# A change to a kernel

A Trainium2 kernel in raw Bass. Each change is traced through the code before it is run; then its result is given, and at the end why.

## The inputs

From the reference program:

~~~python
kernel_name = 'mk_conv_attn_hybrid_d4_conv_nchw128_r4_6cc230'
~~~

The reference program's inputs, by name, type and shape:

~~~text
x: float32 [32, 32, 16, 16]
L0_conv_g: float32 [32]
L0_conv_w_qkv: float32 [384, 32]
L0_conv_mem_kv: float32 [2, 4, 32, 4]
L0_conv_w_out: float32 [32, 128]
L0_conv_b_out: float32 [32]
L1_conv_weight_comp: float32 [32, 169]
L1_conv_kpe: float32 [1, 1, 51, 51]
L2_attn_v_matrix: float32 [4, 8, 1, 32, 32]
L2_attn_q_matrix: float32 [4, 8, 1, 32, 32]
L2_ffn_router_w: float32 [32, 8]
L2_ffn_router_b: float32 [8]
L2_ffn_expert_w: float32 [8, 32, 32]
L2_ffn_expert_b: float32 [8, 32]
L3_attn_Wq: float32 [32, 32]
L3_attn_bq: float32 [32]
L3_attn_Wk: float32 [32, 32]
L3_attn_bk: float32 [32]
L3_attn_Wv: float32 [32, 32]
L3_attn_bv: float32 [32]
L3_attn_Wu: float32 [32, 64]
L3_attn_bu: float32 [64]
L3_attn_pos_w: float32 [1023]
L3_attn_ln_gamma: float32 [64]
L3_attn_ln_beta: float32 [64]
L3_attn_Wf: float32 [64, 32]
L3_attn_bf: float32 [32]
L3_ffn_ffn_w1: float32 [33, 19, 32, 128]
L3_ffn_ffn_b1: float32 [33, 19, 128]
L3_ffn_ffn_w2: float32 [33, 19, 128, 32]
L3_ffn_ffn_b2: float32 [33, 19, 32]
L3_ffn_wq: float32 [33, 19, 32, 32]
L3_ffn_wk: float32 [33, 19, 32, 32]
L3_ffn_wv: float32 [33, 19, 32, 32]
L3_ffn_wo: float32 [33, 19, 32, 32]
L3_ffn_attn_mask: bool [33, 19]
L3_ffn_ffn_mask: bool [33, 19]
~~~

## The kernel

This version passes the check below. Parts that the changes do not touch are left out, as marked.

~~~python
import concourse.bass as bass
import numpy as np
from concourse import mybir
from contextlib import ExitStack
F32 = mybir.dt.float32
BF16 = mybir.dt.bfloat16
I32 = mybir.dt.int32
ALU = mybir.AluOpType
ACT = mybir.ActivationFunctionType
AXX = mybir.AxisListType.X
B, C, H, W = 32, 32, 16, 16
N = H * W
J, G = 4, 8
S = N // 128
COLS = G * N
CH = 512
NCH = COLS // CH
QN = 4
NQ = N // QN
HEADS, DH = 4, 32
MEM = 4
KS, CONV_P = 51, 13
R = H - 1
CLASSES = 9
# ... lines 25 to 27 left out
E = 8
AH, AHD = 4, 8
NB, NOPS, HID = 33, 19, 128
EARLY = 128 + 2 * 23 * W + 384 + C + MEM + 128 + B + 2 + CONV_P ** 2
LASTING = 3 * 128 + AH * 32 + 32 + E + J + E + 2 * C + 9 + 7 * 128 + J * E + NOPS + NB + 1
EPS_GN, EPS_T, EPS_A = 1e-5, 1e-5, 1e-3
class Mem:
    pass
def gather_squares(pe, m, bank, sq, g, first, final):
    for q in range(QN):
# ... lines 38 to 57 stand in the diff
    n = len(parts)
    mean_ready = sem(name + "_mean_ready")
    centred = sem(name + "_centred")
# ... lines 61 to 63 left out
    inverted = sem(name + "_inverted")
    spread = sem(name + "_spread")
    scaled = sem(name + "_scaled")
    shifted = sem(name + "_shifted")
    ps = m.ps
# ... lines 69 to 71 left out
    def run_pe(pe):
# ... lines 73 to 78 left out
        for k in range(NCH):
            pe.wait_ge(squared, n * (k + 1))
            for g in (2 * k, 2 * k + 1):
# ... lines 82 to 88 stand in the diff
            dve.wait_ge(mean_ready, k + 1)
            if ready:
                ready(dve, k)
            for i in range(n):
# ... lines 93 to 100 stand in the diff
    def run_act(act):
        for k in range(NCH):
            for i in range(n):
# ... lines 104 to 106 left out
        act.activation(m.rstd[:, NQ:2 * NQ], ps[:, NCH, 0:NQ], ACT.Sqrt, bias=eps,
# ... lines 108 to 115 left out
    norm = Mem()
    norm.pe, norm.dve, norm.act, norm.done = run_pe, run_dve, run_act, scaled
    norm.shifted = shifted
    return norm
def instance_norm(nc, m, sem, name, src, dst, src_loaded, beside_sp, first_act=None, beside_pool=None, then_act=None):
# ... lines 121 to 124 left out
    done = sem(name + "_done")
    with nc.Block() as block:
        @block.vector
        def _(dve):
# ... lines 129 to 136 left out
            dve.reciprocal(m.inv8[:, :], m.std8[:, :]).then_inc(inv, 1)
            dve.wait_ge(inv, 1)
            for g in range(G):
                c = slice(g * N, (g + 1) * N)
                dve.tensor_scalar(dst[:, c], src[:, c], m.bag[:, 2 * g:2 * g + 1], m.inv8[:, g:g + 1],
                                  ALU.subtract, ALU.mult).then_inc(done, 1)
# ... lines 143 to 157 left out
def linear_attention(nc, m, sem):
    ps = m.ps
# ... lines 160 to 162 left out
    xn = m.tmpA
    squared = sem("la_squared")
    norm2_ready = sem("la_norm2_ready")
# ... lines 166 to 171 stand in the diff
    wvq_made = sem("la_wvq_made")
    classes = sem("la_classes")
    kmax_ready = sem("la_kmax_ready")
# ... lines 175 to 212 left out
    def tile(t, u):
        g, s = divmod(u, S)
        return t[:, :, :].rearrange("p (j g) n -> p j g n", j=J)[:, :, g, s * 128:(s + 1) * 128]
    def by_head(t):
        return t.rearrange("p (j h) -> p j h", j=J)
    with nc.Block() as block:
        @block.tensor
        def _(pe):
            for k in range(NCH):
                pe.wait_ge(squared, k + 1)
# ... lines 223 to 229 stand in the diff
            def project(w):
                p, u = order[w]
                j, g = unit(u)
                rows = slice(32 * j, 32 * j + 32)
                bank_free(pe, w)
                if p == "k":
                    mm = pe.matmul(ps[:, w % 4, :], m.wqkv[rows, 128:256], xn[rows, g * N:(g + 2) * N],
# ... lines 237 to 262 left out
            for w in range(3 * UN + LAG):
# ... lines 264 to 267 left out
                if w == UN + 5:
                    pe.wait_ge(memexp_done, 1)
                    pe.wait_ge(kt_copied, UN)
                    pe.transpose(ps[:, 4, 0:128], m.em[:, :], m.ident[:, :]).then_inc(memt_ready, 1)
# ... lines 272 to 306 left out
        def _(dve):
            own = sem("la_dve")
            dve.tensor_reduce(m.small[:, 0:1], m.memk[:, :], AXX, ALU.max).then_inc(memmax_ready, 1)
            dve.tensor_scalar(m.gs[:, :], m.gcol[:, :], float(C) ** 0.5, None, ALU.mult).then_inc(own, 1)
            dve.wait_ge(own, 1)
            dve.tensor_scalar(m.wqkv[:, :], m.wqkv[:, :], m.gs[:, 0:1], None, ALU.mult).then_inc(w_scaled, 1)
# ... lines 313 to 322 stand in the diff
            for u in range(UN):
                j, g = unit(u)
                b = j * G + g
# ... lines 326 to 332 left out
            dve.tensor_tensor(m.em[:, :].rearrange("p (b m) -> p b m", m=MEM),
                              m.memk[:, None, :].broadcast_to([128, B, MEM]),
                              m.knegmax[:, :, None].broadcast_to([128, B, MEM]), ALU.add).then_inc(memshift_done, 1)
            def normalise(u):
# ... lines 337 to 339 left out
                dve.tensor_reduce(by_head(m.qsum[:, st]), q, AXX, ALU.add).then_inc(qsum_ready, 1)
                dve.wait_ge(qsum_ready, u + 1)
                dve.reciprocal(m.qinv[:, st], m.qsum[:, st]).then_inc(qinv_ready, 1)
# ... lines 343 to 355 left out
            dve.tensor_reduce(m.memsum[:, :], m.em[:, :].rearrange("p (b m) -> p b m", m=MEM), AXX,
                              ALU.add).then_inc(memsum, 1)
            dve.wait_ge(memsum, 1)
            dve.wait_ge(kexp_done, 2 * UN)
            dve.tensor_tensor(m.ksum[:, :], m.ksum[:, :], m.memsum[:, :], ALU.add).then_inc(memsum, 1)
            dve.wait_ge(memsum, 2)
            dve.reciprocal(m.ksum[:, :], m.ksum[:, :]).then_inc(memsum, 1)
# ... lines 363 to 365 left out
            for q in range(B // 4):
                dve.wait_ge(ctx_ready, q + 1)
                dve.tensor_tensor(m.ct[:, 4 * q:4 * q + 4, :], ps[:, q % 4, :].rearrange("p (b d) -> p b d", b=4),
                                  m.blkone[:, None, :].broadcast_to([128, 4, 128]), ALU.mult).then_inc(ctx_copied, 1)
            dve.wait_ge(memsum, 4)
            dve.wait_ge(w2_ready, 1)
            dve.tensor_tensor(m.w2[:, :, :], ps[:, 4:6, :].rearrange("p a (b c) -> p (a b) c", c=C),
                              m.ksum[:, :, None].broadcast_to([128, B, C]), ALU.mult).then_inc(w2_scaled, 1)
            for k in range(NCH):
                c = slice(k * CH, (k + 1) * CH)
                dve.wait_ge(out_ready, k + 1)
                dve.scalar_tensor_tensor(m.x[:, c], ps[:, k, :], m.bout[:, 0:1], m.x[:, c],
                                         ALU.add, ALU.add).then_inc(added, 1)
        @block.scalar
        def _(act):
# ... lines 381 to 384 left out
            act.activation(m.rstd[:, NQ:2 * NQ], ps[:, 4, 0:NQ], ACT.Sqrt).then_inc(norm_ready, 1)
            def copy_transposed(p, u):
                j, g = unit(u)
                b = j * G + g
                if p == 0:
                    act.wait_ge(kt_ready, u + 1)
                    act.activation(ekt[:, b:b + 2, :].rearrange("p b n -> p (b n)"), ps[:, 4 + u % 4, :],
                                   ACT.Copy).then_inc(kt_copied, 1)
                else:
                    act.wait_ge(qt_ready, u + 1)
                    act.activation(tile(qf, u), ps[:, 4 + u % 4, :].rearrange("p (j n) -> p j n", j=J),
                                   ACT.Copy).then_inc(qt_copied, 1)
# ... lines 397 to 408 left out
            for u in range(UN + 4):
                if u < UN:
# ... lines 411 to 413 left out
                    act.activation(tile(vt, u), ps[:, (UN + 2 * u + 1) % 4, :].rearrange("p (j n) -> p j n", j=J),
                                   ACT.Copy).then_inc(v_copied, 1)
                if u == 2:
                    act.wait_ge(memt_ready, 1)
                    act.activation(m.emt[:, :], ps[:, 4, 0:128], ACT.Copy).then_inc(memt_copied, 1)
# ... lines 419 to 421 left out
        def _(sp):
            sp.wait_ge(classes, CLASSES)
            sp.dma_start(m.scratch_w, m.wclass[:, :, :]).then_inc(m.classes_stored, 16)
# ... lines 425 to 432 left out
        def _(pool):
# ... lines 434 to 440 left out
            for q, (lo, hi) in enumerate(CLASS_SPANS):
                n = hi - lo + 1
                pool.tensor_copy(m.wclass[:, :, R - hi:R - lo + 1],
                                 wc[:, CLASS0:CLASS0 + CLASSES, CLASS0 + q:CLASS0 + q + 1]
                                 .broadcast_to([C, CLASSES, n])).then_inc(classes, 1)
            pool.tensor_tensor(m.memv_b[:, :, :], m.memv[:, None, :].broadcast_to([128, B, 128]),
                               m.memmask[:, :, None].broadcast_to([128, B, 128]), ALU.mult).then_inc(memv_masked, 1)
            for u in range(UN):
                q = tile(qt, u).rearrange("p j (h d) -> p j h d", h=HEADS)
                pool.wait_ge(qinv_ready, u + 1)
                pool.tensor_tensor(q, q, by_head(m.qinv[:, 16 * u:16 * u + 16]).unsqueeze(3)
                                   .broadcast_to([128, J, HEADS, DH]), ALU.mult).then_inc(qnorm_done, 1)
def peripheral_convolution(nc, m, sem, d):
    ps = m.ps
    zt = m.tmpA
    T = m.big
# ... lines 457 to 471 left out
    with nc.Block() as block:
# ... lines 473 to 525 left out
        def _(act):
            for q in range(NCH):
                act.wait_ge(yt_ready, q + 1)
                act.activation(zt[:, :].rearrange("p (s g x) -> p g s x", s=S, g=G)[:, 2 * q:2 * q + 2],
                               ps[:, q, :].rearrange("p (g s x) -> p g s x", g=2, s=S),
                               ACT.Copy).then_inc(yt_copied, 1)
            for w in range(0, NT, 2):
                y, s = divmod(w, S)
                act.wait_ge(t_ready, w + 1)
                act.activation(T[:, s, y, :], ps[:, w % 4, :], ACT.Copy).then_inc(t_copied_a, 1)
            for ci in range(C // 4):
                act.wait_ge(out_ready, ci + 1)
                act.activation(m.co[:, ci, :], ps[:, (4 + ci) % 8, 0:N],
                               ACT.Copy).then_inc(out_copied, 1)
        @block.vector
        def _(dve):
            dve.wait_ge(turned, 1)
            dve.tensor_copy(m.kmat[:, :, :].rearrange("p s n -> p (s n)"), ps[:, 4, :]).then_inc(turned_copied, 1)
            for w in range(1, NT, 2):
                y, s = divmod(w, S)
                dve.wait_ge(t_ready, w + 1)
                dve.tensor_copy(T[:, s, y, :], ps[:, w % 4, :]).then_inc(t_copied_v, 1)
# ... lines 548 to 551 left out
            for k in range(NCH):
                c = slice(k * CH, (k + 1) * CH)
                dve.tensor_tensor(m.x[:, c], m.x[:, c], m.tmpB[:, c], ALU.add).then_inc(added, 1)
def linear_transformer(nc, m, sem):
    ps = m.ps
    zt = m.tmpA
    HALVES = range(2)
    GH = G // 2
    def pair(name):
        return [sem(f"lt_{name}_{hf}") for hf in HALVES]
    zt_ready = sem("lt_zt_ready")
    zt_copied = sem("lt_zt_copied")
# ... lines 564 to 584 left out
    def bank_rg(hf):
        return ps[:, 5 + 2 * hf, 0:GH * 32]
    def by_batch(t):
        return t.rearrange("p (g d) -> p g d", g=GH)
    def spread(dve, dst, src):
        return dve.tensor_tensor(dst.rearrange("p g (j c) -> p g j c", j=J),
                                 src.unsqueeze(2).broadcast_to([128, GH, J, 32]),
                                 m.blkone[:, :].rearrange("p (j c) -> p j c", j=J).unsqueeze(1)
                                 .broadcast_to([128, GH, J, 32]), ALU.mult)
    norm = token_norm(m, sem, "ln1", [m.x], [m.z], EPS_T, m.blkmean)
    with nc.Block() as block:
        @block.tensor
# ... lines 597 to 610 stand in the diff
                                   zt[:, t * 128:(t + 1) * 128], zt[:, t * 128:(t + 1) * 128],
                                   start=(s == 0), stop=(s == S - 1))
                if g % GH == GH - 1:
                    mm.then_inc(g_ready[g // GH], 1)
            for L in range(LAYERS):
                for hf in HALVES:
                    pe.wait_ge(g_masked[hf], L + 1)
                    for g in range(GH * hf, GH * hf + GH):
# ... lines 619 to 622 left out
                for hf in HALVES:
                    pe.wait_ge(p_copied[hf], GH // 2 * (L + 1))
# ... lines 625 to 661 left out
        def _(dve):
            norm.dve(dve)
            for hf in HALVES:
                dve.wait_ge(g_ready[hf], 1)
                dve.tensor_tensor(half(gbd, hf), by_batch(ps[:, 5 + 2 * hf, :]),
                                  m.blkone[:, None, :].broadcast_to([128, GH, 128]), ALU.mult).then_inc(g_masked[hf], 1)
            for L in range(LAYERS):
                for hf in HALVES:
# ... lines 670 to 672 left out
                    dve.scalar_tensor_tensor(half(m.amat, hf), by_batch(bank_mw(hf)), 1.0 / (N * ZHEADS),
                                             m.ident32[:, None, :].broadcast_to([128, GH, 32]),
                                             ALU.mult, ALU.add).then_inc(a_made[hf], 1)
                    dve.wait_ge(a_made[hf], L + 1)
                    spread(dve, half(abd, hf), half(m.amat, hf)).then_inc(abd_made[hf], 1)
                if L < LAYERS - 1:
                    for hf in HALVES:
                        dve.wait_ge(g_ready[hf], L + 2)
                        spread(dve, half(gbd, hf), by_batch(bank_rg(hf))).then_inc(g_masked[hf], 1)
            for hf in HALVES:
                dve.wait_ge(wt_copied[hf], LAYERS)
                spread(dve, half(abd, hf), half(m.wt, hf)).then_inc(wbd_made[hf], 1)
# ... lines 685 to 687 left out
            for k in range(NCH):
                c = slice(k * CH, (k + 1) * CH)
                dve.wait_ge(out_ready, k + 1)
                dve.tensor_tensor(m.x[:, c], m.x[:, c], ps[:, (2, 3, 4, 6)[k], :], ALU.add).then_inc(added, 1)
        @block.scalar
        def _(act):
# ... lines 694 to 700 stand in the diff
                    act.wait_ge(p_ready[hf], NCH // 2 * L + q % (NCH // 2) + 1)
                    act.activation(m.pmat[:, 2 * q:2 * q + 2, :].rearrange("p g d -> p (g d)"), ps[:, q, :],
                                   ACT.Copy).then_inc(p_copied[hf], 1)
                for hf in HALVES:
                    if L < LAYERS - 1:
                        act.wait_ge(r_ready[hf], L + 1)
                        act.activation(half(m.rmat, hf), by_batch(bank_rg(hf)), ACT.Copy).then_inc(r_copied[hf], 1)
                    act.wait_ge(wt_ready[hf], L + 1)
                    act.activation(half(m.wt, hf), by_batch(bank_mw(hf)), ACT.Copy).then_inc(wt_copied[hf], 1)
def mixture_of_experts(nc, m, sem):
    ps = m.ps
# ... lines 712 to 727 left out
    def lots(t):
        return t.rearrange("p (t e) -> p t e", e=E)
    norm = token_norm(m, sem, "ln2", [m.x], [m.z], EPS_T, m.blkmean)
    with nc.Block() as block:
        @block.tensor
        def _(pe):
# ... lines 734 to 741 stand in the diff
            gt_ps = ps[:, 1:3, :].rearrange("p a n -> p (a n)").bitcast(BF16)
            for t in range(G * S):
                mm = pe.transpose(gt_ps[:, t * 128:(t + 1) * 128], m.gparts[:, t, :, :].rearrange("p a e -> p (a e)"),
# ... lines 745 to 772 left out
        def _(sp):
            sp.wait_ge(norm.done, NCH)
# ... lines 775 to 777 left out
        def add(dve, k):
            c = slice(k * CH, (k + 1) * CH)
            dve.wait_ge(out_ready, 2 * (k + 1))
            dve.tensor_tensor(m.x[:, c], m.x[:, c], ps[:, 6 + k % 2, :], ALU.add).then_inc(added, 1)
        @block.vector
        def _(dve):
            norm.dve(dve)
            n = 0
            def step(ins):
                nonlocal n
                ins.then_inc(steps, 1)
                n += 1
                dve.wait_ge(steps, n)
            l, k, one, sel = (lots(t) for t in (m.lg, m.key, m.one1, m.sel2))
# ... lines 792 to 798 stand in the diff
            step(dve.scalar_tensor_tensor(k, l, 0.0, rank, ALU.is_ge, ALU.mult))
            step(dve.tensor_reduce(st[:, 1, :], k, AXX, ALU.max))
            step(dve.tensor_tensor(one, k, st[:, 1, :].unsqueeze(2).broadcast_to(bc), ALU.is_equal))
            step(dve.scalar_tensor_tensor(k, one, -3.0e38, l, ALU.mult, ALU.add))
            step(dve.tensor_reduce(st[:, 3, :], k, AXX, ALU.max))
            step(dve.tensor_tensor(k, k, st[:, 3, :].unsqueeze(2).broadcast_to(bc), ALU.is_ge))
            step(dve.tensor_tensor(k, k, rank, ALU.mult))
            step(dve.tensor_reduce(st[:, 1, :], k, AXX, ALU.max))
            step(dve.tensor_tensor(sel, k, st[:, 1, :].unsqueeze(2).broadcast_to(bc), ALU.is_equal))
            step(dve.tensor_tensor(sel, sel, one, ALU.add))
# ... lines 809 to 834 left out
        def _(act):
# ... lines 836 to 839 left out
            for h in range(2):
                act.wait_ge(gt_ready, h + 1)
                act.activation(m.gt[:, h * 1024:(h + 1) * 1024], gt_ps[:, h * 1024:(h + 1) * 1024],
                               ACT.Copy).then_inc(gt_copied, 1)
# ... lines 844 to 846 left out
def squared_attention(nc, m, sem):
    ps = m.ps
# ... lines 849 to 851 left out
    exact = [m.tmpB, m.rstd]
# ... lines 853 to 886 left out
    norm = token_norm(m, sem, "ln3", [m.x], [m.z], EPS_T, m.blkmean)
    with nc.Block() as block:
# ... lines 889 to 899 left out
        @block.tensor
        def _(pe):
            norm.pe(pe)
# ... lines 903 to 915 stand in the diff
            pe.wait_ge(silu_done, 2 * NCH)
            pe.wait_ge(v_done, NCH)
            for g in range(G):
# ... lines 919 to 933 left out
            def scores(u):
# ... lines 935 to 941 left out
                for s in range(S):
                    for k in range(2):
                        rows = slice(64 * k, 64 * k + 64)
# ... lines 945 to 948 left out
            def values(u0):
# ... lines 950 to 953 left out
                for k in range(2):
                    for s in range(S):
                        for u in (u0, u0 + 1):
                            g, hp, j = order[u]
                            h = 2 * hp + k
                            at = 0 if s == 0 else N
# ... lines 960 to 978 left out
        def _(dve):
            norm.dve(dve)
            for x in range(2):
                for k in range(NCH):
# ... lines 983 to 985 left out
                    dve.tensor_tensor(exact[x][:, c], exact[x][:, c], m.qkparts[:, x, 0, c],
                                      ALU.subtract).then_inc(split, 1)
                    dve.wait_ge(split, n + 2 * k + 1)
                    dve.tensor_copy(m.qkparts[:, x, 1, c], exact[x][:, c]).then_inc(split, 1)
                for k in range(NCH):
                    c = slice(k * CH, (k + 1) * CH)
                    dve.wait_ge(split, n + 2 * k + 2)
                    dve.tensor_tensor(m.qkparts[:, x, 2, c], exact[x][:, c], m.qkparts[:, x, 1, c],
                                      ALU.subtract).then_inc(split, 1)
                if x == 0:
# ... lines 996 to 1002 stand in the diff
                dve.tensor_copy(m.pa[:, k * CH:(k + 1) * CH], ps[:, 4 + k, :]).then_inc(pos_copied, 1)
            for w in range(0, len(arrangement), 2):
# ... lines 1005 to 1024 left out
        def _(act):
            norm.act(act)
            for x in range(2):
# ... lines 1028 to 1034 stand in the diff
            for k in range(NCH):
                c = slice(k * CH, (k + 1) * CH)
                act.wait_ge(v_biased, k + 1)
                act.activation(vtok[:, c], vtok[:, c], ACT.Silu).then_inc(v_done, 1)
            for w in range(1, len(arrangement), 2):
                act.wait_ge(arranged_ready, w + 1)
                act.activation(arranged_to(w), ps[:, w % 4, :], ACT.Copy).then_inc(arranged[1], 1)
            def silu(u):
# ... lines 1043 to 1045 left out
                act.activation(a, a, ACT.Silu, scale=1.0 / AHD).then_inc(act_done, 1)
# ... lines 1047 to 1069 left out
    norm = token_norm(m, sem, "sa_norm", [m.sa, m.pa], [m.sa, m.pa], EPS_A, m.blkmean64, gamma)
# ... lines 1071 to 1075 left out
    both = ((1, m.pa), (0, m.sa))
    last_norm = token_norm(m, sem, "ln4", [m.x], [m.h], EPS_T, m.blkmean,
                           ready=lambda eng, k: eng.wait_ge(summed, NCH + k + 1))
    with nc.Block() as block:
# ... lines 1080 to 1089 stand in the diff
                for i, part in enumerate((m.sa, m.pa)):
                    mm = pe.matmul(ps[:, k, :], m.wfbd[:, i, :], part[:, k * CH:(k + 1) * CH],
                                   start=(i == 0), stop=(i == 1))
# ... lines 1093 to 1095 left out
        def _(dve):
            norm.dve(dve)
            for w, (i, part) in enumerate(both):
                for k in range(NCH):
# ... lines 1100 to 1106 stand in the diff
                dve.tensor_tensor(m.x[:, c], m.x[:, c], z[:, c], ALU.add).then_inc(summed, 1)
            for k in range(NCH):
# ... lines 1109 to 1111 left out
                dve.tensor_tensor(m.x[:, c], m.x[:, c], m.tmpB[:, c], ALU.add).then_inc(summed, 1)
            last_norm.dve(dve)
        @block.scalar
        def _(act):
            norm.act(act)
# ... lines 1117 to 1121 left out
def routed_blocks(nc, m, sem):
    ps = m.ps
# ... lines 1124 to 1134 left out
    loaded = sem("rb_loaded")
# ... lines 1136 to 1171 left out
    with nc.Block() as block:
        @block.sync
        def _(sp):
            regs = registers(sp, "sp")
            state(sp, go["sp"], regs)
            with sp.While(lambda: sp.snap(regs[0]) < NB):
                at = sp.snap(regs[0], min_val=0, max_val=NB - 1) * NOPS + sp.snap(regs[1], min_val=0, max_val=NOPS - 1)
                at = sp.snap(at, min_val=0, max_val=NB * NOPS - 1)
                def row(t):
                    return t[bass.ds(at, 1)]
                sp.dma_start(m.w1[:, :], row(m.d_w1).broadcast_to([J, C, HID])).then_inc(up_loaded, 16)
                sp.dma_start(m.wsm[:, :, :].rearrange("d k (j c) -> d k j c", j=J),
                             row(m.d_small)[0].rearrange("d (k c) -> d k c", k=4)[:, :, None, :]
                             .broadcast_to([C, 4, J, C])).then_inc(matrices, 16)
                sp.dma_start(m.w2f[:, :], row(m.d_w2)[0]).then_inc(loaded, 16)
                sp.dma_start(m.b1[:, :], row(m.d_b1)[0]).then_inc(loaded, 16)
                sp.dma_start(m.b2[:, :], row(m.d_b2).broadcast_to([J, C, 1])).then_inc(loaded, 16)
                state(sp, go["sp"], regs)
        @block.tensor
        def _(pe):
            regs = registers(pe, "pe")
            def probe():
                pe.wait_ge(settled, 1)
                pe.transpose(ps[0:1, 0, 0:C], h[0:C, 0:1], m.ident[0:C, 0:C]).then_inc(probed, 1)
                pe.sem_clear(settled)
            def attention():
# ... lines 1198 to 1211 left out
                def scores(u):
# ... lines 1213 to 1219 left out
                    for s in range(S):
                        for i in range(2):
                            rows = slice(32 * (2 * jp + i), 32 * (2 * jp + i) + 32)
# ... lines 1223 to 1226 left out
                def transposes(u):
# ... lines 1228 to 1233 left out
                    for i in range(2):
                        for s in range(S):
                            for ms in range(S):
                                at = (2 * i + s) * N + ms * 128
# ... lines 1238 to 1240 left out
                def values(u):
# ... lines 1242 to 1246 left out
                    for part in range(2):
                        for s in range(S):
                            t = 2 * g + s
                            for i in range(2):
                                j = 2 * jp + i
                                rows = slice(32 * j, 32 * j + 32)
# ... lines 1253 to 1271 left out
            def feed_forward():
                pe.wait_ge(up_loaded, 16)
                def up(w):
                    k, j = divmod(w, J)
                    rows = slice(32 * j, 32 * j + 32)
# ... lines 1277 to 1282 left out
                for k in range(NCH):
                    for w in range(J * (k + 1), min(J * (k + 2), J * NCH)):
                        up(w)
                    if k == 0:
                        pe.wait_ge(loaded, 16 * NLOAD)
# ... lines 1288 to 1310 left out
        def _(act):
            regs = registers(act, "act")
            def clear(loads=False):
# ... lines 1314 to 1316 left out
                if loads:
                    act.wait_ge(matrices, 16)
                    act.wait_ge(up_loaded, 16)
                    act.wait_ge(loaded, 16 * NLOAD)
# ... lines 1321 to 1323 left out
            def attention():
                for k in range(NCH):
                    act.wait_ge(u_ready, k + 1)
                    act.activation(ut[:, k * CH:(k + 1) * CH], ps[:, 4 + k, :], ACT.Copy).then_inc(u_copied, 1)
                def copy_transposed(u):
# ... lines 1329 to 1331 left out
                    act.activation(m.ext[:, u % 2, 0:2 * N], ps[:, 4, :], ACT.Copy).then_inc(t_copied_a, 1)
                    if u % 2:
                        act.activation(m.ext[:, u % 2, 2 * N:4 * N], ps[:, 5, :], ACT.Copy).then_inc(t_copied_v, 1)
# ... lines 1335 to 1347 left out
                for k in range(NCH):
                    act.wait_ge(y_ready, k + 1)
                    act.activation(h[:, k * CH:(k + 1) * CH], ps[:, k, :], ACT.Copy).then_inc(y_copied, 1)
# ... lines 1351 to 1355 left out
            def feed_forward():
                act.wait_ge(loaded, 16 * NLOAD)
# ... lines 1358 to 1382 left out
        def _(dve):
            regs = registers(dve, "dve")
            def choose():
                n = 0
                def step(ins):
                    nonlocal n
                    ins.then_inc(ctl, 1)
                    n += 1
                    dve.wait_ge(ctl, n)
# ... lines 1392 to 1407 left out
                dve.tensor_reduce(sc[:, 3:4], m.cand[:, :], AXX, ALU.add).then_inc(ctl, 1)
                dve.tensor_scalar(m.lim[:, :], sc[:, 2:3], -1.0, None, ALU.add).then_inc(ctl, 1)
                dve.tensor_scalar(m.state[:, 0:1], sc[:, 2:3], -1.0, float(TOP), ALU.mult, ALU.add).then_inc(ctl, 1)
                dve.tensor_scalar(m.state[:, 1:2], sc[:, 1:2], -1.0, float(TOP), ALU.mult, ALU.add).then_inc(ctl, 1)
# ... lines 1412 to 1419 left out
            def attention():
# ... lines 1421 to 1432 left out
                def normalise(g):
                    dve.wait_ge(pv_ready, 2 * (g + 1))
                    dve.reciprocal(m.rd[:, g % 2, :], ps[:, 6 + g % 2, N:2 * N]).then_inc(inv_done, 1)
# ... lines 1436 to 1452 left out
            def feed_forward():
                dve.wait_ge(loaded, 16 * NLOAD)
# ... lines 1455 to 1476 left out
    with nc.Block() as block:
        @block.vector
        def _(dve):
            for k in range(NCH):
                c = slice(k * CH, (k + 1) * CH)
                dve.tensor_tensor(m.x[:, c], m.x[:, c], h[:, c], ALU.add).then_inc(added, 1)
# ... lines 1483 to 1490 left out
def place(nc, m, ctx):
    def sb(name, shape, dt=F32):
        return ctx.enter_context(nc.sbuf_tensor(name, shape, dt))
    m.ps = ctx.enter_context(nc.psum_tensor("ps", [128, 8, CH], F32))
    R_ = sb("R", [128, 4 * B * N])
    P_ = sb("P", [128, 2 * COLS])
    Q_ = sb("Q", [128, 2 * COLS])
# ... lines 1498 to 1500 left out
    m.tmpB, m.rstd = Q_[:, 0:COLS], Q_[:, COLS:2 * COLS]
    def view(at, names, dims, dt=F32, base=R_):
        size = 1
        for d in dims:
            size *= d
        t = base[:, at:at + (size // 2 if dt == BF16 else size)]
        if dt != F32:
            t = t.bitcast(dt)
        if len(dims) == 1:
            return t
        letters = "abcde"[:len(dims)]
        kw = {letters[i]: dims[i] for i in range(1, len(dims))}
        return t.rearrange(f"p ({' '.join(letters)}) -> p {' '.join(letters)}", **kw)
# ... lines 1514 to 1520 left out
    at = 2 * r
# ... lines 1522 to 1530 left out
    at = 3 * r + COLS + 1024
# ... lines 1532 to 1534 left out
    at = 0
# ... lines 1536 to 1558 left out
    def packed(t, dims_of):
        out, at = [], 0
        for dims in dims_of:
            out.append(view(at, "", dims, base=t))
            at += int(np.prod(dims))
        assert at == t.shape[1]
        return out
    m.early = sb("early", [128, EARLY])
# ... lines 1567 to 1569 left out
    m.lasting = sb("lasting", [128, LASTING])
    (m.ident, m.blkone, m.causal, m.headmask, m.ident32, m.rank, m.jmask, m.rb, m.ebrep, m.bv, m.gam,
     m.bet, m.bu, m.bf, m.bqk, m.wqkbd, m.wvbd, m.rwbd, m.wubd, m.wfbd, revop, revstep) = packed(
        m.lasting, [[128], [128], [128], [AH, 32], [32], [E], [J], [E], [C], [C], [2], [2], [2], [1], [2],
# ... lines 1574 to 1580 stand in the diff
    m.sele32 = view(3 * r + 7168, "", [E, 128])
    m.ones32 = sb("ones32", [128, 32])
    m.eps = sb("eps", [128, 2])
    m.gs = sb("gs", [128, 1])
    m.small = sb("small", [128, 4])
    m.bst = sb("bst", [128, 6 * G])
    m.bag = sb("bag", [128, 2 * G])
    m.std8 = sb("std8", [128, G])
    m.inv8 = sb("inv8", [128, G])
    m.kmax = sb("kmax", [128, B])
    m.knegmax = sb("knegmax", [128, B])
    m.ksum = sb("ksum", [128, B])
    m.memsum = sb("memsum", [128, B])
    m.em = m.blkmean
# ... lines 1595 to 1601 stand in the diff
    m.onehot = (view(3 * r + 3200 + 768, "", [23 * W], BF16), view(3 * r + 3200 + 768 + 192, "", [23 * W], BF16))
    m.kmat = view(2 * CH, "", [S, N], base=P_)
    m.ebpart = sb("ebpart", [128, 3, C], BF16)
    m.ebbd = sb("ebbd", [128, 3, 128], BF16)
    m.relt = sb("relt", [128, S, N])
    m.kmat_rev = m.relt
    m.wsm = view(COLS + 12 * N + 6 * CH + 2 * N + 1280, "", [4, 128])[0:C]
    m.w1 = view(0, "", [HID], base=m.early)
    m.w2f = view(128, "", [C], base=m.early)
    m.b1 = sb("b1", [128, 1])
    m.b2 = sb("b2", [128, 1])
# ... lines 1613 to 1632 left out
def load_first(nc, m, sem, d):
    x_loaded = [sem(f"ld_x_loaded_{k}") for k in range(NCH)]
    set_up = sem("ld_set_up")
    def start_sp(sp):
# ... lines 1637 to 1640 left out
        for s in range(S):
            for y in range(H // S):
                first = KS // 2 - R
                src = toeplitz_rows(d.kpe, (first + y + (S - 1 - s) * (H // S)) * KS + first, 1,
                                    (W, [[KS, H], [1, W]]))
                sp.dma_start(m.kmat_rev[16 * y:16 * y + 16, s, :].rearrange("p (y x) -> p y x", y=H),
                             src).then_inc(m.loaded_kpe, 16)
# ... lines 1648 to 1654 stand in the diff
    def set_values(pool):
        pool.memset(m.eps[:, 0:1], EPS_GN).then_inc(set_up, 1)
        pool.memset(m.eps[:, 1:2], EPS_A).then_inc(set_up, 1)
# ... lines 1658 to 1660 left out
def load_second(nc, m, sem, d):
    def start(sp):
        sp.dma_start(m.qv[:, :], d.qv).then_inc(m.loaded, 16)
        sp.dma_start(m.ew4[:, :, :], d.ew4).then_inc(m.loaded, 16)
        sp.dma_start(m.sele32[:, :, :], d.sele).then_inc(m.loaded, 16)
        sp.dma_start(m.masks[:, :, :], d.masks).then_inc(m.loaded, 16)
# ... lines 1667 to 1670 left out
    def first_parts(act):
        for s, t in enumerate((m.ol, m.orr)):
            act.activation(m.onehot[s][:, :], t[:, :], ACT.Copy).then_inc(cast, 1)
        act.wait_ge(m.loaded_classes, 16 * 16)
        for s in range(2):
            act.activation(m.bparts[s][:, 0, :], rest[s], ACT.Copy).then_inc(cast, 1)
    def second_parts(act):
        for s in range(2):
            act.wait_ge(left, s + 1)
            act.activation(m.bparts[s][:, 1, :], rest[s], ACT.Copy).then_inc(cast, 1)
# ... lines 1681 to 1689 left out
def prepare(dve, m, made):
    n = 0
    def step(ins):
        nonlocal n
        ins.then_inc(made, 1)
        n += 1
        dve.wait_ge(made, n)
    dve.wait_ge(m.loaded, 16 * 8)
# ... lines 1698 to 1715 left out
def conv_attn_hybrid(nc, d):
    m = Mem()
    with ExitStack() as ctx:
        def stages(*runs, last=False):
            sems = []
            with ExitStack() as own:
                def sem(name):
                    sems.append(own.enter_context(nc.semaphore(name)))
                    return sems[-1]
# ... lines 1725 to 1750 left out
        m.loaded = ctx.enter_context(nc.semaphore("loaded"))
# ... lines 1752 to 1758 left out
def constants():
# ... lines 1760 to 1762 left out
    out = {"ident": np.eye(128, dtype=f),
# ... lines 1764 to 1766 left out
           "exchange": np.eye(128, dtype=f)[::-1],
           "ident32": (p[:, None] % 32 == np.arange(32)[None, :]).astype(f),
           "rank": np.broadcast_to(np.arange(E, 0, -1), (128, E)).astype(f),
           "revop": (64 - np.arange(NOPS))[None, :].astype(f),
           "revstep": (64 - np.arange(NB + 1))[None, :].astype(f)}
    part, j, e = p // 32, p // E % J, p % E
    live = part < 3
    out["jmask"] = (live[:, None] & (j[:, None] == np.arange(J))).astype(f)
    q = np.arange(2 * J)
    out["sele"] = (live[:, None, None] & (j[:, None, None] == q[None, :, None] // 2)
                   & (e[:, None, None] == 4 * (q[None, :, None] % 2) + p // C)).astype(f)
# ... lines 1778 to 1784 stand in the diff
    sel = np.zeros((3, AH, AHD, 2, 2, 2, 8, AHD), f)
    for x in range(2):
        for h in range(AH):
            for term, part_of in enumerate(terms[x]):
                sel[part_of, h, :, x, h // 2, h % 2, term, :] = np.eye(AHD)
    out["selqk"] = sel.reshape(96, 512)
    for name, first, lo in (("ol", 0, -R), ("orr", 1, -R + 8)):
        t = np.zeros((8, 16, 23, 16), f)
# ... lines 1793 to 1798 left out
def kernel(**inputs):
# ... lines 1800 to 1804 left out
    def tile(t):
        return np.tile(t, (J, 1))
# ... lines 1807 to 1811 left out
    def rows(t, n=128):
# ... lines 1813 to 1818 left out
    early = [c["exchange"], c["ol"], c["orr"], tile(a["L0_conv_w_qkv"].T), a["L0_conv_w_out"].T,
             a["L0_conv_mem_kv"][0].reshape(HEADS * DH, MEM),
             np.tile(a["L0_conv_mem_kv"][1].transpose(2, 0, 1).reshape(MEM, HEADS * DH), (B, 1)), c["memmask"],
             tile(a["L0_conv_g"].reshape(C, 1)), tile(a["L0_conv_b_out"].reshape(C, 1)),
             below(a["L1_conv_weight_comp"])]
    lasting = [c["ident"], c["blkone"], c["causal"], c["headmask"].reshape(128, -1), c["ident32"], c["rank"],
               c["jmask"], rows(a["L2_ffn_router_b"]), np.tile(eb, (128 // E, 1)), rows(a["L3_attn_bv"]),
# ... lines 1826 to 1860 left out
~~~

## The check

Each version is built for the chip and then run in the instruction-level simulator with its race detector on. The run must end, and the outputs must be finite and agree with the reference within bounds. A version can fail by a data race, a semaphore race, a deadlock, NaN or inf, wrong values, a read of memory that it has not written, or a refusal by the build. The simulator fills memory that was never written with NaN and refuses most reads of bytes that still belong to an earlier tile. The race detector takes semaphore waits and drains, with what follows from them, as order. Queue order serves between TensorE's matmuls and transposes, except in the row-tile case below; on another engine it does not order a compute instruction's write after an earlier compute instruction's read, whatever the distance. It also counts as data races, when nothing orders them, two engines on one PSUM bank and 32-partition quadrant, reads included; two matmuls from different row tiles of one tiling mode into one bank and quadrant; and two Pool instructions in which different Q7 cores both read or both write the same 16 partitions, the cores being counted from each operand's start partition. A wait on an engine's compute instruction covers its earlier compute instructions. Most reads of SBUF or PSUM bytes last written under another tensor's name are refused, padding included.

## Change 1, to the kernel above

~~~diff
--- before.py
+++ after.py
@@ -38,20 +38,18 @@
         mm = pe.matmul(m.ps[32 * q:32 * q + 32, bank, 0:NQ], m.gather[:, g, :],
                        sq[:, g * N + q * NQ:g * N + (q + 1) * NQ], start=first, stop=final)
     return mm
-SPREAD_SETS = ((0, 0, G // 2), (4, G // 2, G))
-BANKS_FREE = NCH // 2
 def spread_rows(pe, m, spread):
-    for bank, g0, g1 in SPREAD_SETS:
-        for g in range(g0, g1):
-            for q in range(QN):
-                mm = pe.matmul(m.ps[:, bank + q, (g - g0) * NQ:(g - g0 + 1) * NQ],
-                               m.scatter[32 * q:32 * q + 32, g, :], m.rstd[32 * q:32 * q + 32, 0:NQ],
-                               start=True, stop=True)
-        mm.then_inc(spread, 1)
+    for q in range(QN):
+        mm = pe.matmul(m.ps[:, q, :], m.scatter[32 * q:32 * q + 32, 0:128], m.rows[32 * q:32 * q + 32, :],
+                       start=True, stop=True)
+    mm.then_inc(spread, 1)
+def expand_rows(dve, m, inverted):
+    dve.wait_ge(inverted, 1)
+    return dve.tensor_tensor(m.rows[:, :].rearrange("p (g n) -> p g n", g=G),
+                             m.rstd[:, None, 0:NQ].broadcast_to([128, G, NQ]),
+                             m.scatter[:, 128:128 + G].unsqueeze(2).broadcast_to([128, G, NQ]), ALU.mult)
 def spread_chunk(m, k):
-    bank, g0, g1 = SPREAD_SETS[k // BANKS_FREE]
-    at = (2 * k - g0) * NQ
-    return m.ps[:, bank:bank + QN, at:at + 2 * NQ].rearrange("p q (g n) -> p g q n", g=2)
+    return m.ps[:, 0:QN, 2 * k * NQ:2 * (k + 1) * NQ].rearrange("p q (g n) -> p g q n", g=2)
 def by_quarter(t):
     return t.rearrange("p (g q n) -> p g q n", g=2, q=QN)
 def token_norm(m, sem, name, parts, outs, eps, mean_w, gamma=None, ready=None):
@@ -82,7 +80,7 @@
                 for i in range(n):
                     mm = gather_squares(pe, m, NCH, sq[i], g, g == 0 and i == 0, g == G - 1 and i == n - 1)
         mm.then_inc(var_ready, 1)
-        pe.wait_ge(inverted, 1)
+        pe.wait_ge(inverted, 2)
         spread_rows(pe, m, spread)
     def run_dve(dve):
         for k in range(NCH):
@@ -93,8 +91,9 @@
                 dve.tensor_tensor(ch(outs[i], k), ch(parts[i], k), ps[:, k, :], ALU.subtract).then_inc(centred, 1)
         dve.wait_ge(std_ready, 1)
         dve.reciprocal(m.rstd[:, 0:NQ], m.rstd[:, NQ:2 * NQ]).then_inc(inverted, 1)
+        expand_rows(dve, m, inverted).then_inc(inverted, 1)
         for k in range(NCH):
-            dve.wait_ge(spread, k // BANKS_FREE + 1)
+            dve.wait_ge(spread, 1)
             for i in range(n):
                 o = by_quarter(ch(outs[i], k))
                 dve.tensor_tensor(o, o, spread_chunk(m, k), ALU.mult).then_inc(scaled, 1)
@@ -166,6 +165,7 @@
     norm_ready = sem("la_norm_ready")
     inv_ready = sem("la_inv_ready")
     spread = sem("la_spread")
+    expanded = sem("la_expanded")
     w_scaled = sem("la_w_scaled")
     xn_ready = sem("la_xn_ready")
     proj_ready = sem("la_proj_ready")
@@ -223,7 +223,7 @@
                 for g in (2 * k, 2 * k + 1):
                     mm = gather_squares(pe, m, 4, m.tmpB, g, g == 0, g == G - 1)
             mm.then_inc(norm2_ready, 1)
-            pe.wait_ge(inv_ready, 2)
+            pe.wait_ge(expanded, 2)
             spread_rows(pe, m, spread)
             pe.wait_ge(w_scaled, 1)
             pe.wait_ge(xn_ready, NCH)
@@ -313,10 +313,11 @@
             dve.wait_ge(norm_ready, 1)
             dve.tensor_scalar(m.rstd[:, NQ:2 * NQ], m.rstd[:, NQ:2 * NQ], 1e-12, None, ALU.max).then_inc(inv_ready, 1)
             dve.wait_ge(inv_ready, 1)
-            dve.reciprocal(m.rstd[:, 0:NQ], m.rstd[:, NQ:2 * NQ]).then_inc(inv_ready, 1)
+            dve.reciprocal(m.rstd[:, 0:NQ], m.rstd[:, NQ:2 * NQ]).then_inc(expanded, 1)
+            expand_rows(dve, m, expanded).then_inc(expanded, 1)
             for k in range(NCH):
                 c = slice(k * CH, (k + 1) * CH)
-                dve.wait_ge(spread, k // BANKS_FREE + 1)
+                dve.wait_ge(spread, 1)
                 dve.tensor_tensor(by_quarter(xn[:, c]), by_quarter(m.z[:, c]), spread_chunk(m, k),
                                   ALU.mult).then_inc(xn_ready, 1)
             dve.wait_ge(memmax_ready, 1)
@@ -597,14 +598,14 @@
         def _(pe):
             norm.pe(pe)
             for q in range(NCH):
-                pe.wait_ge(norm.done, max(q + 1, BANKS_FREE))
+                pe.wait_ge(norm.done, q + 1)
                 for i in range(4):
                     t = 4 * q + i
-                    mm = pe.transpose(ps[:, q, i * 128:(i + 1) * 128], m.z[:, t * 128:(t + 1) * 128], m.ident[:, :])
+                    mm = pe.transpose(ps[:, 4 + q, i * 128:(i + 1) * 128], m.z[:, t * 128:(t + 1) * 128], m.ident[:, :])
                 mm.then_inc(zt_ready, 1)
             for g in range(G):
                 if g % 2 == 0:
-                    pe.wait_ge(zt_copied, g // 2 + 1)
+                    pe.wait_ge(zt_copied, max(g // 2 + 1, 2))
                 for s in range(S):
                     t = 2 * g + s
                     mm = pe.matmul(ps[:, 5 + 2 * (g // GH), (g % GH) * 128:(g % GH) * 128 + 128],
@@ -694,7 +695,7 @@
             norm.act(act)
             for q in range(NCH):
                 act.wait_ge(zt_ready, q + 1)
-                act.activation(zt[:, q * CH:(q + 1) * CH], ps[:, q, :], ACT.Copy).then_inc(zt_copied, 1)
+                act.activation(zt[:, q * CH:(q + 1) * CH], ps[:, 4 + q, :], ACT.Copy).then_inc(zt_copied, 1)
             for L in range(LAYERS):
                 for q in range(NCH):
                     hf = q // (NCH // 2)
@@ -734,8 +735,8 @@
             norm.pe(pe)
             for t in range(G * S):
                 if t % 4 == 0:
-                    pe.wait_ge(norm.done, max(t // 4 + 1, BANKS_FREE))
-                mm = pe.matmul(ps[:, 0, t * 32:(t + 1) * 32], z[:, t * 128:(t + 1) * 128], m.rwbd[:, :],
+                    pe.wait_ge(norm.done, t // 4 + 1)
+                mm = pe.matmul(ps[:, 5, t * 32:(t + 1) * 32], z[:, t * 128:(t + 1) * 128], m.rwbd[:, :],
                                start=True, stop=True)
             mm.then_inc(logits_ready, 1)
             pe.wait_ge(parts_made, 4)
@@ -792,7 +793,7 @@
             bc = [128, NT, E]
             st = m.stat
             dve.wait_ge(logits_ready, 1)
-            step(dve.tensor_tensor(l, lots(ps[:, 0, :]), m.rb[:, None, :].broadcast_to(bc), ALU.add))
+            step(dve.tensor_tensor(l, lots(ps[:, 5, :]), m.rb[:, None, :].broadcast_to(bc), ALU.add))
             step(dve.tensor_reduce(st[:, 0, :], l, AXX, ALU.max))
             rank = m.rank[:, None, :].broadcast_to(bc)
             step(dve.tensor_tensor(l, l, st[:, 0, :].unsqueeze(2).broadcast_to(bc), ALU.subtract))
@@ -903,13 +904,15 @@
             for x in range(2):
                 for k in range(NCH):
                     if x == 0:
-                        pe.wait_ge(norm.done, max(k + 1, BANKS_FREE))
-                    pe.matmul(ps[:, NCH * x + k, :], m.wqkbd[:, x, :], z[:, k * CH:(k + 1) * CH],
+                        pe.wait_ge(norm.done, k + 1)
+                    elif k == 0:
+                        pe.wait_ge(norm.done, NCH)
+                    pe.matmul(ps[:, NCH * (1 - x) + k, :], m.wqkbd[:, x, :], z[:, k * CH:(k + 1) * CH],
                               start=True, stop=True).then_inc(projected, 1)
             for t in range(G * S):
                 if t % 4 == 0:
                     pe.wait_ge(silu_done, t // 4 + 1)
-                mm = pe.matmul(ps[:, t // 4, (t % 4) * 128:(t % 4) * 128 + 128], z[:, t * 128:(t + 1) * 128],
+                mm = pe.matmul(ps[:, 4 + t // 4, (t % 4) * 128:(t % 4) * 128 + 128], z[:, t * 128:(t + 1) * 128],
                                m.wvbd[:, :], start=True, stop=True)
                 if t % 4 == 3:
                     mm.then_inc(v_ready, 1)
@@ -996,7 +999,7 @@
                     for k in range(NCH):
                         dve.wait_ge(v_ready, k + 1)
                         dve.tensor_tensor(vtok[:, k * CH:(k + 1) * CH].rearrange("p (a d) -> p a d", d=32),
-                                          ps[:, k, :].rearrange("p (a d) -> p a d", d=32),
+                                          ps[:, 4 + k, :].rearrange("p (a d) -> p a d", d=32),
                                           m.bv[:, None, :].broadcast_to([128, 16, 32]), ALU.add).then_inc(v_biased, 1)
             for k in range(NCH):
                 dve.wait_ge(pos_ready, k + 1)
@@ -1028,7 +1031,7 @@
                 for k in range(NCH):
                     c = slice(k * CH, (k + 1) * CH)
                     act.wait_ge(projected, NCH * x + k + 1)
-                    act.activation(exact[x][:, c], ps[:, NCH * x + k, :], ACT.Silu,
+                    act.activation(exact[x][:, c], ps[:, NCH * (1 - x) + k, :], ACT.Silu,
                                    bias=m.bqk[:, x:x + 1]).then_inc(silu_done, 1)
                     act.wait_ge(silu_done, NCH * x + k + 1)
                     act.activation(m.qkparts[:, x, 0, c], exact[x][:, c], ACT.Copy).then_inc(cast_done, 1)
@@ -1080,10 +1083,11 @@
         @block.tensor
         def _(pe):
             norm.pe(pe)
-            for w, (i, _) in enumerate(both):
-                pe.wait_ge(norm.done, 2 * BANKS_FREE if w == 0 else 2 * NCH)
+            for i, _ in both:
                 for k in range(NCH):
-                    pe.matmul(ps[:, 4 * w + k, :], m.wubd[:, i, :], z[:, k * CH:(k + 1) * CH],
+                    if i == 0:
+                        pe.wait_ge(norm.done, 2 * NCH)
+                    pe.matmul(ps[:, 4 * i + k, :], m.wubd[:, i, :], z[:, k * CH:(k + 1) * CH],
                               start=True, stop=True).then_inc(u_ready, 1)
             for k in range(NCH):
                 pe.wait_ge(gated, NCH + k + 1)
@@ -1100,7 +1104,7 @@
                     c = slice(k * CH, (k + 1) * CH)
                     dve.wait_ge(norm.shifted, 2 * k + i + 1)
                     dve.wait_ge(u_ready, NCH * w + k + 1)
-                    dve.scalar_tensor_tensor(part[:, c], ps[:, 4 * w + k, :], m.bu[:, i:i + 1], part[:, c],
+                    dve.scalar_tensor_tensor(part[:, c], ps[:, 4 * i + k, :], m.bu[:, i:i + 1], part[:, c],
                                              ALU.add, ALU.mult).then_inc(gated, 1)
             for k in range(NCH):
                 c = slice(k * CH, (k + 1) * CH)
@@ -1574,7 +1578,8 @@
                     [2, 128], [128], [J * E], [2, 128], [2, 128], [NOPS], [NB + 1]])
     m.revop, m.revstep = revop[0:1], revstep[0:1]
     m.gather = sb("gather", [128, G, B])
-    m.scatter = sb("scatter", [128, G, 128])
+    m.scatter = sb("scatter", [128, 128 + G])
+    m.rows = m.rstd[:, 2 * NQ:2 * NQ + CH]
     m.identb = sb("identb", [128, 128], BF16)
     m.blkmean = sb("blkmean", [128, 128])
     m.blkmean64 = sb("blkmean64", [128, 128])
@@ -1595,7 +1600,7 @@
     m.emt = m.blkmean64
     m.qmax, m.qsum, m.qinv = (m.z[:, i * 256:(i + 1) * 256] for i in range(3))
     m.w2 = view(0, "", [B, C], base=P_)
-    m.wclass = view(COLS + 512, "", [CLASSES, 2 * R + 1], base=Q_)[0:C]
+    m.wclass = view(COLS + 640, "", [CLASSES, 2 * R + 1], base=Q_)[0:C]
     m.bl = view(3 * r, "", [C, W])
     m.br = view(3 * r + CH, "", [C, W])
     m.bparts = (view(0, "", [3, CH], BF16, base=P_), view(3 * r + 3200, "", [3, CH], BF16))
@@ -1648,7 +1653,7 @@
         sp.wait_ge(m.loaded, 16 * 4)
     def start_act(act):
         act.dma_start(m.gather[:, :, :], d.gather).then_inc(m.loaded, 16)
-        act.dma_start(m.scatter[:, :, :], d.scatter).then_inc(m.loaded, 16)
+        act.dma_start(m.scatter[:, :], d.scatter).then_inc(m.loaded, 16)
         act.dma_start(m.early[:, :], d.early).then_inc(m.loaded, 16)
         act.dma_start(m.lasting[:, :], d.lasting).then_inc(m.loaded, 16)
         act.wait_ge(set_up, 4)
@@ -1778,7 +1783,7 @@
     b = np.arange(B)
     own = (p[:, None] // C == b[None, :] % J)[:, None, :] & (b[None, None, :] // J == np.arange(G)[None, :, None])
     out["gather"] = own.astype(f)
-    out["scatter"] = np.tile(own.transpose(2, 1, 0), (QN, 1, 1)).astype(f)
+    out["scatter"] = np.tile(np.concatenate([own.any(axis=1).T, own.any(axis=0).T], axis=1), (QN, 1)).astype(f)
     out["headmask"] = np.broadcast_to(np.arange(32)[None, :] // AHD == np.arange(AH)[:, None],
                                       (128, AH, 32)).astype(f)
     terms = ((0, 0, 0, 1, 1, 2), (0, 1, 2, 0, 1, 0))
~~~

### Trace

1. Hunks in order.
   - `spread_rows`/`expand_rows`/`spread_chunk`: four K=32 matmuls of 512 columns into banks 0-3, a new DVE product into `m.rows`, and all chunks read from banks 0-3.
   - `token_norm`: PE waits `inverted` 2, DVE expands, and every chunk waits `spread` 1.
   - `linear_attention`: new semaphore `expanded`, with the same pattern.
   - `linear_transformer`: transposes go to bank 4+q, waits become `norm.done` q+1 and `zt_copied` max(g//2+1, 2), and ACT reads bank 4+q.
   - `mixture_of_experts`: logits move to bank 5.
   - `squared_attention`: x=0 goes to banks 4-7, x=1 to banks 0-3, and V to 4-7.
   - Gate stage: bank 4*i+k, with a wait only for i == 0.
   - `place`: scatter becomes [128, 136], rows is rstd[128:640], wclass is at COLS+640.
   - `start_act` and `constants`: the DMA and data of the new scatter.

2. Does the new factorisation give the same numbers? `own` is [128, G, B]. `own.any(axis=1).T` is [32, 128], true where p//32 == b%4. `own.any(axis=0).T` is [32, 8], true where b//4 == g. Rows hold rstd[b, n] where b//4 == g, otherwise 0. Contracting over b leaves the one b with b%4 == p//32 and b//4 == g, as before. The shape is [32, 136] tiled by 4, so [128, 136], equal to 128+G. Output column g*64+n of bank q is what `spread_chunk` reads: k=0 takes 0:128, k=1 takes 128:256, k=3 takes 384:512. The values agree.

3. Are the new operands legal? Each matmul writes 512 fp32, which is one bank. The stationary operand is 32 rows by 128 columns and the moving one 32 rows by 512, both starting at partition 32q. The four row tiles go to banks 0, 1, 2 and 3, so no two share a bank. The DVE product has both inputs starting at partition 0 in SBUF. All 128 partitions of rstd[0:64] are written by the reciprocal. Legal.

4. Do rows collide inside rstd? The reciprocal writes columns 0:64 from 64:128, and rows take 128:640. `wclass` has 9*31 = 279 columns at COLS+640 of Q_, or rstd column 640 up to 919. It begins exactly where rows end, so the Pool writes and the SP DMA of `wclass` do not touch rows. This closes on the offset 640. Other views of that region would stand in left-out lines.

5. Are the norm's semaphores sound? The reciprocal brings `inverted` to 1, `expand_rows` waits for 1 and brings it to 2, and PE waits for 2. That wait also covers the earlier DVE `centred` reads of banks 0-3, so the spread may overwrite them. Bank 4 was read by the ACT Sqrt, which DVE awaited through `std_ready` before the reciprocal, so PE is ordered after that read too. In `linear_attention`, `inv_ready` reaches 1, then `expanded` goes 1, 2 and PE waits 2. The projections into banks 0-3 come after `pe.wait_ge(xn_ready, NCH)`, when all four DVE reads of the spread are over. Closed.

6. `linear_transformer`, transposes. q=0: PE waits `norm.done` 1 and writes bank 4, while DVE may still read spread chunks 1-3 in banks 0-3. The banks are disjoint. q=1 writes bank 5, q=2 bank 6, q=3 bank 7 after `norm.done` 4. ACT copies q from bank 4+q after `zt_ready` q+1 and brings `zt_copied` to q+1. This part is ordered.

7. The Gram matmuls follow on PE, with `ps[:, 5 + 2 * (g // GH), ...]` and GH = 4. For g = 0..3 the bank is 5. At g=0 the wait is max(1, 2) = 2, so ACT's read of bank 5 (q=1) is over. At g=2 the wait is max(2, 2) = 2, same bank. Good for the first half.

8. Second half: for g = 4..7 the bank is 5+2 = 7. At g=4 the wait is max(4//2+1, 2) = 3. Is ACT's read of bank 7 over? That read is q=3, `act.activation(zt[:, 3*CH:4*CH], ps[:, 7, :])`, and it alone raises `zt_copied` from 3 to 4. PE waits 4 only at g=6. So the matmuls of g=4, with `start=(s == 0)`, write bank 7 columns 0:128, and those of g=5 columns 128:256, while ACT's q=3 copy may be unstarted or running.

9. Does something else order the two? ACT's q=3 copy waits `zt_ready` 4, which PE raised before the g loop; that orders the copy after the transposes, not before the g=4 matmul. PE has seen ACT only up to copy q=2. The loop lines between the transposes and the g=4 matmul contain no other wait. In the removed arrangement the transposes lay in banks 0-3, so bank 7 held only second-half spread data, and the wait of 3 needed to cover only the operand zt chunk 2. The new max(..., 2) covers bank 5 but not bank 7. The Trainium skill's page "PSUM — Partial Sum Buffer" says a TensorE write and a ScalarE read of one bank and quadrant at once raise a collision, and that synchronisation must go by bank and quadrant. Here even the bytes 0:256 overlap: a write after a read with no order.

10. The remaining places. MoE logits in bank 5 start after the Sqrt read of bank 4, and no spread lies in bank 5. The `gt_ps` transposes into banks 1-2 wait for `parts_made` 4. The DVE step before them that reads the logits comes after all of `norm.dve`, so banks 1-2 should be free; the lines incrementing `parts_made` are left out.

11. `squared_attention`: x=0 chunk k goes to bank 4+k, and x=1 to bank k after `norm.done` 4, clear of the spread reads. V group k in bank 4+k waits `silu_done` k+1, the ACT read of that bank. `exact[1]` overwrites rstd, rows included, after `projected` 5, which is behind the spread matmuls on PE. DVE reads V from 4+k, and PE waits `v_done` 4 before going on. Closed.

12. Gate stage: i=1 goes first to banks 4-7 with no extra wait; bank 4's reader is covered by `inverted`. i=0 goes to banks 0-3 after `norm.done` 8, which is 2*NCH for two parts. DVE reads 4*i+k with `u_ready` NCH*w+k+1, matching the issue order. The output matmul in bank k waits `gated` 5+k, the DVE read of that bank. Closed.

13. Weighing. The arithmetic, the rows region and the other stages hold on the printed lines. The one fault found is in `linear_transformer`: the g=4 matmul writes bank 7 after `zt_copied` 3, whereas ACT's read of bank 7 ends at 4. The missing order is there on every schedule, so a detector working from waits should report it whatever the timing. The run is expected to stop on a PSUM data race between TensorE and ScalarE on bank 7; wrong values would be only a consequence of it.

Verdict before the run: it fails with a data race (chance of passing: 4 in 100).

### Result

The version failed with a data race.

~~~text
PsumBankConflict: PSUM bank conflict (core 0): Activation READ(ps) and the earlier PE WRITE(ps) both use PSUM bank 7, partitions 0-31, and nothing orders them: the earlier instruction is PE instruction #680 and engine Activation is only synchronized with PE instructions through #671.
Prior Instruction I-1795 :  PE Matmult wait:S[lt_zt_copied]>=3 out=[dt.float32@ps_set+3584:[[4096, 128], [1, 128]]] in=[dt.float32@tmpA_set+1024:[[2048, 128], [1, 128]], dt.float32@tmpA_set+1024:[[2048, 128], [1, 128]]] start_tensor_calc=True stop_tensor_calc=False tile_size=(128, 128) tile_position=(0, 0) 
Current Instruction I-2149 : ACT Activation wait:S[lt_zt_ready]>=4 out=[dt.float32@tmpA_set+1536:[[2048, 128], [1, 512]]] in=[dt.float32@ps_set+3584:[[4096, 128], [1, 512]], 0, 1, 0] func=ActivationFunctionType.Copy  update:S[lt_zt_copied]++1
~~~

## Trying a fix

Step 8 found this: PE #680, I-1795, waits `lt_zt_copied` only to 3 and writes bank 7; Activation I-2149 still reads it. The line `max(g // 2 + 1, 2)` is at fault. The repair must wait for 4 at g=4, keeping 2 for bank 5.

~~~diff
--- before.py
+++ after.py
@@ -606,5 +606,5 @@
             for g in range(G):
                 if g % 2 == 0:
-                    pe.wait_ge(zt_copied, max(g // 2 + 1, 2))
+                    pe.wait_ge(zt_copied, 2 * (g // GH) + 2)
                 for s in range(S):
                     t = 2 * g + s
~~~

The waits become 2, 2, 4, 4 at g = 0, 2, 4, 6. Each covers the operand chunk and the ACT read of bank 5 or 7. ACT's copies need only `zt_ready`, raised before the g loop, so no cycle arises. The remaining risk is a fault hidden behind this one, in later stages or in an unprinted view over `m.rows` or `m.wclass`. The printed later bank moves appear ordered, so a pass is likely. Chance of passing: 88 in 100.

The patched version passed the check.

The run confirms the wait of 4 before g=4, and no second fault shows; the patched version was not run on a chip. It cures the fault and adds no order beyond the need: the wait of 2 for bank 5 stays. It gives up only the overlap of the g=4 and g=5 matmuls with ACT's q=3 copy, which was the race. Every printed part of the change is kept, apart from the count of this one wait.

## Why change 1 failed

The rule comes from the message: two engines on one PSUM bank and quadrant need an order. A wait that suffices for the operand need not free the bank that is written.

In the kernel before the change ACT's copies read banks 0-3, and DVE's spread reads of bank 7 ended before `norm.done` 4, which PE awaited at q=3.

A chip could be harmed. The PSUM page says such a pair, when the two accesses meet in time, raises a collision and mostly gives wrong reads, and columns 0:256 of the transposes (g=4 and g=5) could be overwritten before the copy. The chip case was not run.

The trace in hindsight. Step 8 decided it, and step 9 ruled out any other ordering; the message confirms both. One detail is false: step 9 speaks of the bytes 0:256, but g=4 and g=5 write the fp32 columns 0:256 of the bank, which are 1024 bytes per partition; the overlap it argues from is real. Step 10 rested on left-out lines for `parts_made`, and step 4 left other views of the region open. The patched version keeps the rows, the bank 5 logits and the gate-stage arrangement and passes, which settles those doubts for the checker. The trace named no second fault, and none showed.

To carry over. When a change moves a producer's tiles to other PSUM banks, find for every later write to those banks the accesses by other engines that come before it in the same bank and quadrant, and check that the write is ordered after them as well as after what its operands need.
